# A change to a kernel

A Trainium2 kernel in Tile for eight cores. Each change is traced through the code before it is run; then its result is given, and at the end why.

## The reference

~~~python
import numpy as np
import jax
import jax.numpy as jnp
def _softmax(x, axis=-1):
    return jax.nn.softmax(x, axis=axis)
def _gelu(x):
    return jax.nn.gelu(x, approximate=True)
def _silu(x):
    return jax.nn.silu(x)
def _sigmoid(x):
    return jax.nn.sigmoid(x)
def _layernorm(x, axis=-1, eps=1e-05):
    m = jnp.mean(x, axis=axis, keepdims=True)
    v = jnp.var(x, axis=axis, keepdims=True)
    return (x - m) / jnp.sqrt(v + eps)
def _scatter_add(tgt, idx, src, axis=0):
    return tgt.at[idx].add(src)
def _segment_sum(src, seg, n):
    return jax.ops.segment_sum(src, seg, n)
kernel_name = 'mk_adj_preln_d2_adj_r2_f7a256'
def setup_float32(seed: int=0):
    np.random.seed(seed)
    _w = jnp.asarray
    def _rec_inputs():
        import jax
        import jax.numpy as jnp
        _gk = jax.random.key(0)
        x = 7.22e-05 + 1 * jax.random.normal(jax.random.fold_in(_gk, 1), (4096, 512), jnp.float32)
        _a = jax.random.bernoulli(jax.random.fold_in(_gk, 2), 0.00195312, (4096, 4096))
        _a = jnp.logical_or(_a, jnp.swapaxes(_a, -1, -2))
        _a = jnp.logical_or(_a, jnp.eye(4096, dtype=bool))
        _af = _a.astype(jnp.float32)
        adj = _af
        return (x, adj)
    x, adj = _rec_inputs()
    def _L0_gnn_setup():
        import jax, jax.numpy as jnp
        import numpy as np
        N = 4096
        D = 512
        key = jax.random.key(0)
        ks = jax.random.split(key, 13)
        w_scale = 1.0 / np.sqrt(D)
        inp = {'query': jax.random.normal(ks[0], (N, D), dtype=jnp.float32), 'key': jax.random.normal(ks[1], (N, D), dtype=jnp.float32), 'value': jax.random.normal(ks[2], (N, D), dtype=jnp.float32), 'adj_matrix': jax.random.randint(ks[3], (N, N), 0, 2).astype(jnp.float32), 'Wq': jax.random.normal(ks[4], (D, D), dtype=jnp.float32) * w_scale, 'bq': jax.random.normal(ks[5], (D,), dtype=jnp.float32) * 0.01, 'Wk': jax.random.normal(ks[6], (D, D), dtype=jnp.float32) * w_scale, 'bk': jax.random.normal(ks[7], (D,), dtype=jnp.float32) * 0.01, 'Wv': jax.random.normal(ks[8], (D, D), dtype=jnp.float32) * w_scale, 'bv': jax.random.normal(ks[9], (D,), dtype=jnp.float32) * 0.01, 'Wm': jax.random.normal(ks[10], (D, D), dtype=jnp.float32) * w_scale, 'bm': jax.random.normal(ks[11], (D,), dtype=jnp.float32) * 0.01}
        return inp
    _L0_gnn_all = _L0_gnn_setup()
    _L0_gnn_in = {k: v for k, v in _L0_gnn_all.items() if k in ('key', 'value', 'Wq', 'bq', 'Wk', 'bk', 'Wv', 'bv', 'Wm', 'bm')}
    del _L0_gnn_all
    def _L1_gnn_setup():
        import jax, jax.numpy as jnp
        import numpy as np
        N = 4096
        IN_FEATURES = 512
        OUT_FEATURES = 512
        key = jax.random.key(0)
        k_x, k_adj, k_w, k_b = jax.random.split(key, 4)
        x = jax.random.normal(k_x, (N, IN_FEATURES), dtype=jnp.float32)
        adj = jax.random.uniform(k_adj, (N, N), dtype=jnp.float32)
        stdv = 1.0 / np.sqrt(OUT_FEATURES)
        weight = jax.random.uniform(k_w, (IN_FEATURES, OUT_FEATURES), dtype=jnp.float32, minval=-stdv, maxval=stdv)
        bias = jax.random.uniform(k_b, (OUT_FEATURES,), dtype=jnp.float32, minval=-stdv, maxval=stdv)
        return {'x': x, 'adj': adj, 'weight': weight, 'bias': bias}
    _L1_gnn_all = _L1_gnn_setup()
    _L1_gnn_in = {k: v for k, v in _L1_gnn_all.items() if k in ('weight', 'bias')}
    del _L1_gnn_all
    return {'x': x, 'adj': adj, 'L0_gnn_key': _L0_gnn_in['key'], 'L0_gnn_value': _L0_gnn_in['value'], 'L0_gnn_Wq': _L0_gnn_in['Wq'], 'L0_gnn_bq': _L0_gnn_in['bq'], 'L0_gnn_Wk': _L0_gnn_in['Wk'], 'L0_gnn_bk': _L0_gnn_in['bk'], 'L0_gnn_Wv': _L0_gnn_in['Wv'], 'L0_gnn_bv': _L0_gnn_in['bv'], 'L0_gnn_Wm': _L0_gnn_in['Wm'], 'L0_gnn_bm': _L0_gnn_in['bm'], 'L1_gnn_weight': _L1_gnn_in['weight'], 'L1_gnn_bias': _L1_gnn_in['bias']}
def reference_float32(x, adj, L0_gnn_key, L0_gnn_value, L0_gnn_Wq, L0_gnn_bq, L0_gnn_Wk, L0_gnn_bk, L0_gnn_Wv, L0_gnn_bv, L0_gnn_Wm, L0_gnn_bm, L1_gnn_weight, L1_gnn_bias):
    import jax
    import jax.numpy as jnp
    def _L0_gnn_ref(query, key, value, adj_matrix, Wq, bq, Wk, bk, Wv, bv, Wm, bm):
        import jax, jax.numpy as jnp
        import numpy as np
        N = 4096
        D = 512
        q = query @ Wq.T + bq
        k = key @ Wk.T + bk
        v = value @ Wv.T + bv
        scale = q.shape[0] ** 0.5
        scores = jnp.einsum('nd,md->nm', q, k) / scale
        adj_scores = scores * adj_matrix
        adj_scores = jnp.where(jnp.abs(adj_scores) < 1e-05, -1000000000.0, adj_scores)
        prob = jax.nn.softmax(adj_scores, axis=-1)
        x = jnp.einsum('nm,md->nd', prob, v)
        return x @ Wm.T + bm
    def _L1_gnn_ref(x, adj, weight, bias):
        import jax, jax.numpy as jnp
        import numpy as np
        N = 4096
        IN_FEATURES = 512
        OUT_FEATURES = 512
        support = jnp.matmul(x, weight)
        output = jnp.matmul(adj, support)
        return output + bias
    h = jnp.maximum(_layernorm(x, axis=-1), 0.0)
    x = x + _L0_gnn_ref(h, L0_gnn_key, L0_gnn_value, adj, L0_gnn_Wq, L0_gnn_bq, L0_gnn_Wk, L0_gnn_bk, L0_gnn_Wv, L0_gnn_bv, L0_gnn_Wm, L0_gnn_bm)
    h = jnp.maximum(_layernorm(x, axis=-1), 0.0)
    x = x + _L1_gnn_ref(h, adj, L1_gnn_weight, L1_gnn_bias)
    return x
_drawn_inputs = setup_float32
def setup_float32(seed=0):
    import zlib
    import numpy as np
    out = dict(_drawn_inputs(seed))
    spreads = {}
    factors = {'L0_gnn_bq': 64.0,
     'L0_gnn_bk': 64.0,
     'L0_gnn_bv': 5.008,
     'L0_gnn_bm': 4.352,
     'L1_gnn_bias': 8.0}
    for name, (base, spread) in spreads.items():
        noise = np.random.default_rng([zlib.crc32(name.encode()), seed]).standard_normal(out[name].shape)
        drawn = base * np.exp(spread * noise) if base else spread * noise
        out[name] = jnp.asarray(drawn.astype(out[name].dtype))
    for name, factor in factors.items():
        out[name] = (out[name] * factor).astype(out[name].dtype)
    return out
def setup_inputs():
    return {k: jnp.asarray(v).astype(jnp.bfloat16) for k, v in setup_float32(0).items()}
def reference(**inputs):
    out = reference_float32(**{k: v.astype(jnp.float32) for k, v in inputs.items()})
    return jax.tree.map(lambda v: v.astype(jnp.bfloat16), out)
~~~

## The kernel

This version passes the check below. Lines that stand in the diff are not repeated here, as marked.

~~~python
from contextlib import ExitStack
import concourse.bass as bass
import concourse.tile as tile
from concourse import mybir
from concourse.masks import make_identity
# ... lines 6 to 21 stand in the diff
    out_d = outs[0]
    pid = nc.partition_id()
    def rows(ap):
        return ap.rearrange("(q r j) d -> q r j d", q=4, r=16, j=64)
    with (
        tc.tile_pool(name="const", bufs=1) as const,
        tc.tile_pool(name="big", bufs=1) as big,
        tc.psum_pool(name="psA", bufs=4) as psA,
        tc.psum_pool(name="psV", bufs=2) as psV,
        tc.psum_pool(name="psT", bufs=2) as psT,
# ... lines 32 to 53 stand in the diff
        def evac(out, in_):
            evac_n[0] += 1
            if evac_n[0] % 2:
# ... lines 57 to 161 stand in the diff
                    nc.tensor.transpose(
# ... lines 163 to 171 stand in the diff
                for k in range(4):
# ... lines 173 to 233 stand in the diff
                    av[:, bass.ds(pid * 2 + rr, 1), :, q * 1024 : q * 1024 + 1024].rearrange(
# ... lines 235 to 304 stand in the diff
            sl = work.tile([128, 512], BF, name="supl")
# ... lines 306 to 356 stand in the diff
~~~

## The check

Each version is built for the chip and then run in the instruction-level simulator with its race detector on. The run must end, and the outputs must be finite and agree with the reference within bounds. A version can fail by a data race, a semaphore race, a deadlock, NaN or inf, wrong values, a read of memory that it has not written, or a refusal by the build. The simulator fills memory that was never written with NaN and refuses most reads of bytes that still belong to an earlier tile. Tile gives a tile its slot at its first write; tiles of one tag take their slots in the order in which the code first writes them, while other ready work may be reordered; a deadlock over slots is found when the kernel is built.

## Change 1, to the kernel above

~~~diff
--- before.py
+++ after.py
@@ -6,16 +6,16 @@
 BF = mybir.dt.bfloat16
 F32 = mybir.dt.float32
 U32 = mybir.dt.uint32
+U16 = mybir.dt.uint16
 ALU = mybir.AluOpType
 ACT = mybir.ActivationFunctionType
 GROUPS = [list(range(8))]
 DOWN = 1e-9
 S0 = DOWN / 64.0
-EPS = 1.40625 * 2.0**-47
-assert EPS < 1e-5 * DOWN < EPS + 2.0**-54
+THR = 1e-5 * DOWN
 def input_shard_spec():
     cores = ("core_a", "core_b", "hbm")
-    return {"L0_gnn_key": (cores, None), "L0_gnn_Wk": (None, cores), "L0_gnn_Wm": (cores, None)}
+    return {"L0_gnn_Wm": (cores, None)}
 def kernel(tc, ins, outs):
     nc = tc.nc
     x_d, adj_d = ins["x"], ins["adj"]
@@ -32,22 +32,23 @@
         ExitStack() as ctx,
     ):
         ctx.enter_context(tc.manual_schedule(engines={mybir.EngineType.PE, mybir.EngineType.SP}))
-        keyT = big.tile([128, 8, 2048], BF, name="keyT", offset=0)
-        VW = [big.tile([128, 8, 512], BF, name=f"VW{s}", offset=32768 + s * 8192) for s in range(4)]
+        keyT = [big.tile([128, 8, 512], BF, name=f"keyT{q}", offset=q * 8192) for q in range(4)]
+        val = [big.tile([128, 8, 2, 512], BF, name=f"val{h}", offset=32768 + h * 16384) for h in range(2)]
+        warm = const.tile([128, 512], BF, name="lb")
+        nc.vector.memset(warm[:], 0.0)
         ident = const.tile([128, 128], BF, name="ident")
         make_identity(nc, ident[:])
         ones = const.tile([1, 128], BF, name="ones")
         nc.gpsimd.memset(ones[:], 1.0)
-        mhalf = const.tile([128, 1], F32, name="mhalf")
+        mhalf = const.tile([128, 4], F32, name="mhalf")
         nc.gpsimd.memset(mhalf[:], -0.5)
         qkT = const.tile([128, 4, 512], BF, name="qkT")
         xb = const.tile([128, 4, 512], BF, name="xb")
-        xf = const.tile([128, 4, 512], BF, name="xf")
-        lb = const.tile([128, 512], BF, name="lb")
         wl = const.tile([128, 4, 512], BF, name="wl")
+        W2g = const.tile([128, 8, 320], BF, name="W2g")
+        brow = const.tile([1, 1024], BF, name="brow")
         c_s = const.tile([128, 4], F32, name="c_s")
         bqk_s = const.tile([128, 4], F32, name="bqk_s")
-        u_b = const.tile([128, 4], BF, name="u_b")
         def mm(ps, lhsT, rhs, start, stop):
             nc.tensor.matmul(ps, lhsT, rhs, start=start, stop=stop)
         evac_n = [0]
@@ -57,105 +58,122 @@
                 nc.scalar.copy(out, in_)
             else:
                 nc.vector.tensor_copy(out, in_)
-        def layernorm_relu(pool, xin, h_out):
-            st = pool.tile([128, 6], F32, name="ln_st")
-            nc.vector.bn_stats(st[:], xin)
-            mv = pool.tile([128, 2], F32, name="ln_mv")
-            nc.vector.bn_aggr(mv[:], st[:])
-            ve = pool.tile([128, 1], F32, name="ln_ve")
-            nc.vector.tensor_scalar(ve[:], mv[:, 1:2], 1e-5, None, ALU.add)
-            rs = pool.tile([128, 1], F32, name="ln_rs")
-            nc.gpsimd.tensor_tensor(rs[:], ve[:], mhalf[:], ALU.pow)
-            nm = pool.tile([128, 1], F32, name="ln_nm")
-            nc.vector.scalar_tensor_tensor(nm[:], mv[:, 0:1], -1.0, rs[:], ALU.mult, ALU.mult)
-            nc.scalar.activation(h_out, xin, ACT.Relu, bias=nm[:], scale=rs[:])
+        def transposes(src):
+            ps = psT.tile([128, 512], BF, name="tp")
+            for a in range(4):
+                nc.tensor.transpose(ps[:, a * 128 : a * 128 + 128], src[:, a * 128 : a * 128 + 128], ident[:])
+            return ps
         work = ctx.enter_context(tc.tile_pool(name="work", bufs=2))
-        wqp = ctx.enter_context(tc.tile_pool(name="wqp", bufs=6))
         av = rows(adj_d)
         def load_adj(t):
             rr, par = divmod(t, 2)
-            a = work.tile([128, 4096], BF, name="adj")
+            a = work.tile([128, 4096], BF, name="adj", bufs=3)
+            if t == 1:
+                nc.gpsimd.tensor_copy(a[0:1, 0:2], kTl[3][0:1, 0:2])
             for q in range(4):
                 nc.sync.dma_start(
                     a[q * 32 : q * 32 + 32, :],
                     av[q, bass.ds(pid * 2 + rr, 1), :, :].rearrange("r (j u) m -> j u (r m)", u=2)[:, par, :],
                 )
             return a
-        with (
-            tc.tile_pool(name="head", bufs=1) as hp,
-            tc.tile_pool(name="hwork", bufs=2) as hw,
-        ):
-            Mg = hp.tile([128, 8, 320], BF, name="Mg")
-            W2g = hp.tile([128, 8, 320], BF, name="W2g")
-            with tc.collective(
-                replica_groups=GROUPS, shared_outs=[Mg[:], W2g[:], keyT[:]] + [v[:] for v in VW], sems=7
-            ) as cc:
-                kt = hp.tile([128, 4, 512], BF, name="kt")
-                nc.sync.dma_start(kt[:], ins["L0_gnn_key"].rearrange("(a p) d -> p a d", p=128))
+        def load_val(engine, h):
+            v = rows(ins["L0_gnn_value"])
+            for q in range(4):
+                engine.dma_start(
+                    val[h][q * 32 : q * 32 + 32, :, :, :].rearrange("p r u d -> p r (u d)"),
+                    v[q, 8 * h : 8 * h + 8, :, :].rearrange("r (j u) d -> j r (u d)", u=2),
+                )
+        with tc.tile_pool(name="head", bufs=1) as hp:
+            with tc.collective(replica_groups=GROUPS, shared_outs=[k[:] for k in keyT] + [W2g[:]], sems=5) as cc:
+                kt = hp.tile([128, 1, 4, 512], BF, name="kt")
+                nc.sync.dma_start(
+                    kt[:], ins["L0_gnn_key"].rearrange("(q i k) d -> k i q d", q=4, i=8)[:, bass.ds(pid, 1), :, :]
+                )
                 wq = hp.tile([128, 4, 512], BF, name="wq")
-                wk = hp.tile([128, 4, 64], BF, name="wk")
+                wk = hp.tile([128, 4, 512], BF, name="wk")
                 wv = hp.tile([128, 4, 512], BF, name="wv")
                 wm = hp.tile([64, 512], BF, name="wm")
-                nc.scalar.dma_start(wk[:], ins["L0_gnn_Wk"].rearrange("(p k) d -> p k d", p=128))
-                nc.scalar.dma_start(wq[:], ins["L0_gnn_Wq"].rearrange("(p k) d -> p k d", p=128))
+                for w_, n in ((wq, "L0_gnn_Wq"), (wk, "L0_gnn_Wk"), (wv, "L0_gnn_Wv")):
+                    nc.scalar.dma_start(w_[:], ins[n].rearrange("(p k) d -> p k d", p=128))
                 vecs = hp.tile([128, 3, 4], BF, name="vecs")
                 for n, b in enumerate(["L0_gnn_bq", "L0_gnn_bk", "L0_gnn_bv"]):
                     nc.gpsimd.dma_start(vecs[:, n, :], ins[b].rearrange("(p k) -> p k", p=128))
-                brow = hp.tile([1, 1024], BF, name="brow")
                 nc.gpsimd.dma_start(brow[:, 0:512], ins["L0_gnn_bm"].rearrange("(a p) -> a p", a=1))
                 nc.gpsimd.dma_start(brow[:, 512:1024], ins["L1_gnn_bias"].rearrange("(a p) -> a p", a=1))
-                xt = hp.tile([128, 2, 1024], BF, name="xt")
-                vt = hp.tile([128, 2, 1024], BF, name="vt")
-                for dst, src in ((xt, x_d), (vt, ins["L0_gnn_value"])):
-                    v = rows(src)
-                    for q in range(4):
-                        nc.sync.dma_start(
-                            dst[q * 32 : q * 32 + 32, :, :],
-                            v[q, bass.ds(pid * 2, 2), :, :].rearrange("r (j u) d -> j r (u d)", u=2),
+                xv = rows(x_d)
+                for q in range(4):
+                    nc.sync.dma_start(
+                        xb[q * 32 : q * 32 + 32, :, :].rearrange("p (r u) d -> p r (u d)", u=2),
+                        xv[q, bass.ds(pid * 2, 2), :, :].rearrange("r (j u) d -> j r (u d)", u=2),
+                    )
+                nc.sync.dma_start(wm[:], ins["L0_gnn_Wm"][:, :])
+                adjs = [load_adj(0)]
+                def bcast(sem, dst, src):
+                    inc = cc.remote_dma_broadcast_einops(dst, src, remote_sem=cc.sems[sem], repeat="R p f -> S p R f")
+                    cc.wait_inc(cc.sems[sem], inc, acquire=[dst])
+                ps = psA.tile([128, 512], F32, name="sc")
+                for k in range(8):
+                    mm(ps[:], warm[:, 0:128], warm[:], True, True)
+                kTl = []
+                for q in range(4):
+                    ps = transposes(kt[:, 0, q, :])
+                    k_ = hp.tile([128, 512], BF, name=f"kTl{q}")
+                    evac(k_[:], ps[:])
+                    bcast(q, keyT[q][:], k_[:])
+                    kTl.append(k_)
+                st = hp.tile([128, 4, 6], F32, name="st")
+                mv = hp.tile([128, 4, 2], F32, name="mv")
+                for t in range(4):
+                    nc.vector.bn_stats(st[:, t, :], xb[:, t, :])
+                for t in range(4):
+                    nc.vector.bn_aggr(mv[:, t, :], st[:, t, :])
+                ve = hp.tile([128, 4], F32, name="ve")
+                nc.vector.tensor_scalar(ve[:], mv[:, :, 1], 1e-5, None, ALU.add)
+                rs = hp.tile([128, 4], F32, name="rs")
+                nc.gpsimd.tensor_tensor(rs[:], ve[:], mhalf[:], ALU.pow)
+                nm = hp.tile([128, 4], F32, name="nm")
+                nc.vector.scalar_tensor_tensor(nm[:], mv[:, :, 0], -1.0, rs[:], ALU.mult, ALU.mult)
+                h = []
+                for t in range(4):
+                    h_ = hp.tile([128, 512], BF, name=f"h{t}")
+                    if t % 2:
+                        nc.scalar.activation(h_[:], xb[:, t, :], ACT.Relu, bias=nm[:, t : t + 1], scale=rs[:, t : t + 1])
+                    else:
+                        nc.vector.tensor_scalar(
+                            h_[:], xb[:, t, :], rs[:, t : t + 1], nm[:, t : t + 1], ALU.mult, ALU.add
                         )
-                    if dst is xt:
-                        nc.sync.dma_start(wm[:], ins["L0_gnn_Wm"][:, :])
-                        nc.sync.dma_start(wv[:], ins["L0_gnn_Wv"].rearrange("(p k) d -> p k d", p=128))
-                xtv = xt[:].rearrange("p r (u d) -> p (r u) d", u=2)
-                vtv = vt[:].rearrange("p r (u d) -> p (r u) d", u=2)
-                adjs = [load_adj(0), load_adj(1)]
-                def bcast(sem, dst, src):
-                    return cc.remote_dma_broadcast_einops(dst, src, remote_sem=cc.sems[sem], repeat="R p f -> S p R f")
-                kTl = hp.tile([128, 4, 512], BF, name="kTl")
-                kinc = 0
-                for db in range(4):
-                    ps = psT.tile([128, 512], BF, name="tp")
+                    h.append(h_)
+                M = hp.tile([128, 4, 512], BF, name="M")
+                for a in range(4):
+                    ps = psA.tile([128, 512], F32, name="sc")
+                    for k in range(4):
+                        mm(ps[:], wq[:, k, a * 128 : a * 128 + 128], wk[:, k, :], k == 0, k == 3)
+                    evac(M[:, a, :], ps[:])
+                u_b = hp.tile([128, 4], BF, name="u_b")
+                psu = psV.tile([128, 512], F32, name="pv")
+                for g, w_ in ((0, wk), (1, wq)):
                     for a in range(4):
-                        nc.tensor.transpose(ps[:, a * 128 : a * 128 + 128], kt[:, a, db * 128 : db * 128 + 128], ident[:])
-                    evac(kTl[:, db, :], ps[:])
-                kinc = bcast(0, keyT[:], kTl[:].rearrange("p a b -> p (a b)"))
-                ml = hp.tile([128, 320], BF, name="ml")
-                nc.gpsimd.memset(ml[:, 256:320], 0.0)
-                ps = psA.tile([128, 512], F32, name="sc")
-                for a in range(4):
-                    for k in range(4):
-                        mm(ps[:, a * 64 : a * 64 + 64], wq[:, k, a * 128 : a * 128 + 128], wk[:, k, :], k == 0, k == 3)
-                for k in range(4):
-                    mm(ps[0:1, 256:320], vecs[:, 0, k : k + 1], wk[:, k, :], k == 0, k == 3)
-                nc.vector.tensor_copy(ml[:, 0:256], ps[:, 0:256])
-                nc.vector.tensor_copy(ml[0:1, 256:320], ps[0:1, 256:320])
-                inc = bcast(1, Mg[:], ml[:])
-                cc.wait_inc(cc.sems[1], inc, acquire=[Mg[:]])
-                bB = hp.tile([128, 8, 128], BF, name="bB")
-                nc.vector.tensor_copy(bB[:, 0:4, :], vecs[:, 0, :].unsqueeze(2).to_broadcast([128, 4, 128]))
-                psu = psV.tile([128, 512], F32, name="pv")
-                for a in range(4):
-                    for k in range(4):
-                        mm(psu[:, a : a + 1], wq[:, k, a * 128 : a * 128 + 128], vecs[:, 1, k : k + 1], k == 0, k == 3)
-                nc.vector.tensor_copy(u_b[:], psu[:, 0:4])
+                        for k in range(4):
+                            mm(
+                                psu[:, g * 4 + a : g * 4 + a + 1],
+                                w_[:, k, a * 128 : a * 128 + 128],
+                                vecs[:, g, k : k + 1],
+                                k == 0,
+                                k == 3,
+                            )
+                nc.vector.tensor_scalar(bqk_s[:], psu[:, 0:4], S0, None, ALU.mult)
+                nc.vector.tensor_copy(u_b[:], psu[:, 4:8])
+                bB = hp.tile([128, 4, 128], BF, name="bB")
+                nc.vector.tensor_copy(bB[:], vecs[:, 0, :].unsqueeze(2).to_broadcast([128, 4, 128]))
                 hT = hp.tile([128, 4, 512], BF, name="hT")
                 for t in range(4):
-                    h = hw.tile([128, 512], BF, name="h")
-                    layernorm_relu(hw, xtv[:, t, :], h[:])
-                    ps = psT.tile([128, 512], BF, name="tp")
-                    for a in range(4):
-                        nc.tensor.transpose(ps[:, a * 128 : a * 128 + 128], h[:, a * 128 : a * 128 + 128], ident[:])
-                    evac(hT[:, :, t * 128 : t * 128 + 128], ps[:].rearrange("p (a n) -> p a n", a=4))
+                    ps = transposes(h[t][:])
+                    dst = hT[:, :, t * 128 : t * 128 + 128]
+                    src = ps[:].rearrange("p (a n) -> p a n", a=4)
+                    if t % 2:
+                        nc.scalar.activation(dst, src, ACT.Relu)
+                    else:
+                        nc.vector.tensor_scalar(dst, src, 0.0, None, ALU.max)
                 wmT = hp.tile([128, 4, 64], BF, name="wmT")
                 ps = psT.tile([128, 512], BF, name="tp")
                 for k in range(4):
@@ -163,9 +181,24 @@
                         ps[:, k * 64 : k * 64 + 64], wm[:].rearrange("o (p k) -> o p k", k=4)[:, :, k], ident[0:64, 0:64]
                     )
                 nc.vector.tensor_copy(wmT[:], ps[:, 0:256].rearrange("p (k o) -> p k o", k=4))
+                for kb in range(4):
+                    ps = psA.tile([128, 512], F32, name="sc")
+                    for a in range(4):
+                        mm(ps[:], M[:, a, kb * 128 : kb * 128 + 128], hT[:, a, :], a == 0, a == 3)
+                    if kb % 2:
+                        nc.vector.tensor_scalar(qkT[:, kb, :], ps[:], S0, bqk_s[:, kb : kb + 1], ALU.mult, ALU.add)
+                    else:
+                        nc.scalar.activation(qkT[:, kb, :], ps[:], ACT.Identity, bias=bqk_s[:, kb : kb + 1], scale=S0)
+                psc = psV.tile([128, 512], F32, name="pv")
+                for t in range(4):
+                    for a in range(4):
+                        mm(psc[:, t : t + 1], hT[:, a, t * 128 : t * 128 + 128], u_b[:, a : a + 1], a == 0, False)
+                    for k in range(4):
+                        mm(psc[:, t : t + 1], bB[:, k, :], vecs[:, 1, k : k + 1], False, k == 3)
+                nc.vector.tensor_scalar(c_s[:], psc[:, 0:4], S0, None, ALU.mult)
                 w2l = hp.tile([128, 320], BF, name="w2l")
                 nc.gpsimd.memset(w2l[:, 256:320], 0.0)
-                ps = psA.tile([128, 512], F32, name="sc")
+                ps = psV.tile([128, 512], F32, name="pv")
                 for a in range(4):
                     for k in range(4):
                         mm(ps[:, a * 64 : a * 64 + 64], wv[:, k, a * 128 : a * 128 + 128], wmT[:, k, :], k == 0, k == 3)
@@ -173,61 +206,19 @@
                     mm(ps[0:1, 256:320], vecs[:, 2, k : k + 1], wmT[:, k, :], k == 0, k == 3)
                 nc.vector.tensor_copy(w2l[:, 0:256], ps[:, 0:256])
                 nc.vector.tensor_copy(w2l[0:1, 256:320], ps[0:1, 256:320])
-                inc = bcast(2, W2g[:], w2l[:])
-                cc.wait_inc(cc.sems[2], inc, acquire=[W2g[:]])
-                M = hp.tile([128, 4, 512], BF, name="M")
-                nc.vector.tensor_copy(
-                    M[:].rearrange("p a (R c) -> p R a c", R=8), Mg[:, :, 0:256].rearrange("p R (a c) -> p R a c", a=4)
-                )
-                bqrow = hp.tile([1, 512], BF, name="bqrow")
-                nc.vector.tensor_copy(bqrow[:].rearrange("p (R c) -> p R c", R=8), Mg[0:1, :, 256:320])
-                psu = psV.tile([128, 512], F32, name="pv")
-                for kb in range(4):
-                    mm(psu[:, kb : kb + 1], bqrow[:, kb * 128 : kb * 128 + 128], ones[:, 0:1], True, True)
-                nc.vector.tensor_scalar(bqk_s[:], psu[:, 0:4], S0, None, ALU.mult)
-                for kb in range(4):
-                    ps = psA.tile([128, 512], F32, name="sc")
-                    for a in range(4):
-                        mm(ps[:], M[:, a, kb * 128 : kb * 128 + 128], hT[:, a, :], a == 0, a == 3)
-                    nc.scalar.activation(qkT[:, kb, :], ps[:], ACT.Identity, bias=bqk_s[:, kb : kb + 1], scale=S0)
-                psc = psV.tile([128, 512], F32, name="pv")
-                for t in range(4):
-                    for a in range(4):
-                        mm(psc[:, t : t + 1], hT[:, a, t * 128 : t * 128 + 128], u_b[:, a : a + 1], a == 0, False)
-                    for k in range(4):
-                        mm(psc[:, t : t + 1], bB[:, k, :], vecs[:, 1, k : k + 1], False, k == 3)
-                nc.vector.tensor_scalar(c_s[:], psc[:, 0:4], S0, None, ALU.mult)
-                vwl = hp.tile([128, 4, 512], BF, name="vwl")
-                for s in range(4):
-                    ps = psT.tile([128, 512], BF, name="tp")
-                    for a in range(4):
-                        nc.tensor.transpose(ps[:, a * 128 : a * 128 + 128], vtv[:, s, a * 128 : a * 128 + 128], ident[:])
-                    vTt = hw.tile([128, 512], BF, name="vTt")
-                    evac(vTt[:], ps[:])
-                    ps2 = psA.tile([128, 512], F32, name="sc")
-                    for a in range(4):
-                        mm(ps2[:], vTt[:, a * 128 : a * 128 + 128], W2g[:, :, a * 64 : a * 64 + 64], a == 0, a == 3)
-                    evac(vwl[:, s, :], ps2[:])
-                    bcast(3 + s, VW[s][:], vwl[:, s, :])
-                cc.wait_inc(cc.sems[0], kinc, acquire=[keyT[:]])
-                for s in range(4):
-                    cc.wait_inc(cc.sems[3 + s], kinc, acquire=[VW[s][:]])
-                ps = psV.tile([128, 512], F32, name="pv")
-                mm(ps[:], ones[:], W2g[0:1, :, 256:320], True, False)
-                mm(ps[:], ones[:], brow[:, 0:512], False, True)
-                for t in range(4):
-                    nc.vector.tensor_tensor(xb[:, t, :], ps[:], xtv[:, t, :], ALU.add)
-                ps = psV.tile([128, 512], F32, name="pv")
-                mm(ps[:], ones[:], brow[:, 512:1024], True, True)
-                nc.vector.tensor_copy(lb[:], ps[:])
-                nc.sync.dma_start(wl[:], ins["L1_gnn_weight"].rearrange("(k p) d -> p k d", p=128))
+                bcast(4, W2g[:], w2l[:])
+                adjs.append(load_adj(1))
+                nc.gpsimd.tensor_copy(val[0][0:1, 0, 0, 0:2], kTl[3][0:1, 0:2])
+                load_val(nc.gpsimd, 0)
+                adjs.append(load_adj(2))
         mid = ctx.enter_context(tc.tile_pool(name="mid", bufs=1, reuse_waits="tile"))
+        PTs = [mid.tile([128, 4, 1024], BF, name=f"PT{t}") for t in range(2)]
         SUP = [mid.tile([128, 8, 512], BF, name=f"sup{t}") for t in range(2)]
         adjT = [mid.tile([128, 16, 4, 64], BF, name=f"adjT{t}") for t in range(2)]
-        PTs = [mid.tile([128, 4, 1024], BF, name=f"PT{t}") for t in range(2)]
-        def transpose_adj(t, dst):
+        lb = warm
+        def load_adjq(t):
             rr, par = divmod(t, 2)
-            a = work.tile([128, 4, 1024], BF, name="adjq", bufs=1)
+            a = work.tile([128, 4, 1024], BF, name="adj", bufs=3)
             for q in range(4):
                 nc.sync.dma_start(
                     a[q * 32 : q * 32 + 32, :, :],
@@ -235,70 +226,106 @@
                         "b r (j u) m -> j u b (r m)", u=2
                     )[:, par],
                 )
+            return a
+        def transpose_adj(a, dst):
             d = dst[:].rearrange("p r b f -> p r (b f)").bitcast(U32).rearrange("p r (b n) -> p r b n", b=4)
             for bn in range(4):
                 nc.vector.transpose(d[:, :, bn, :], a[:, bn, :].bitcast(U32).rearrange("p (r j) -> p r j", r=16))
-        def scores(t, hook=None):
+        chains = []
+        def tick():
+            for c in list(chains):
+                c[0] -= 1
+                if c[0] == 0:
+                    try:
+                        c[0] = next(c[1])
+                    except StopIteration:
+                        chains.remove(c)
+        mx, w = {}, {}
+        def scores(t, q):
             a = adjs[t]
-            mx = work.tile([128, 4], F32, name="mx")
-            w = []
-            for q in range(4):
-                if hook and q == 3:
-                    hook()
-                t1 = work.tile([128, 1024], BF, name="t1")
-                for c2 in range(2):
-                    c = 2 * q + c2
-                    ps = psA.tile([128, 512], F32, name="sc")
-                    for kb in range(4):
-                        mm(ps[:], qkT[:, kb, t * 128 : t * 128 + 128], keyT[:, c, kb * 512 : kb * 512 + 512], kb == 0, kb == 3)
-                    nc.scalar.activation(t1[:, c2 * 512 : c2 * 512 + 512], ps[:], ACT.Identity, bias=c_s[:, t : t + 1])
-                wq_ = wqp.tile([128, 1024], BF, name="w")
-                nc.vector.tensor_tensor(wq_[:], t1[:], a[:, q * 1024 : q * 1024 + 1024], ALU.mult)
-                mk = work.tile([128, 1024], BF, name="mk", bufs=1)
-                nc.vector.tensor_scalar(mk[:], wq_[:], -EPS, EPS, ALU.max, ALU.min)
-                nc.vector.tensor_tensor(mk[:], mk[:], wq_[:], ALU.is_equal)
-                nc.vector.tensor_tensor_reduce(
-                    wq_[:], wq_[:], mk[:], 1.0 / DOWN, -3.0e38, ALU.subtract, ALU.max, mx[:, q : q + 1]
-                )
-                w.append(wq_)
+            if q == 0:
+                mx[t] = work.tile([128, 4], F32, name="mx")
+                w[t] = []
+            t1 = work.tile([128, 1024], BF, name="t1")
+            for c in range(2):
+                ps = psA.tile([128, 512], F32, name="sc")
+                for kb in range(4):
+                    mm(
+                        ps[:],
+                        qkT[:, kb, t * 128 : t * 128 + 128],
+                        keyT[q][:, 4 * c : 4 * c + 4, kb * 128 : kb * 128 + 128],
+                        kb == 0,
+                        kb == 3,
+                    )
+                nc.scalar.activation(t1[:, c * 512 : c * 512 + 512], ps[:], ACT.Identity, bias=c_s[:, t : t + 1])
+            w_ = work.tile([128, 1024], BF, name="w", bufs=6)
+            nc.vector.tensor_tensor(w_[:], t1[:], a[:, q * 1024 : q * 1024 + 1024], ALU.mult)
+            mk = work.tile([128, 1024], BF, name="mk")
+            if q % 2:
+                nc.scalar.activation(mk[:], w_[:], ACT.Abs)
+            else:
+                nc.vector.tensor_scalar(mk[:].bitcast(U16), w_[:].bitcast(U16), 0x7FFF, None, ALU.bitwise_and)
+            nc.vector.tensor_scalar(mk[:], mk[:], THR, None, ALU.is_lt)
+            nc.vector.tensor_tensor_reduce(
+                w_[:], w_[:], mk[:], 1.0 / DOWN, -3.0e38, ALU.subtract, ALU.max, mx[t][:, q : q + 1]
+            )
+            w[t].append(w_)
+        def softmax(t):
             nmx = work.tile([128, 1], F32, name="nmx")
-            nc.vector.tensor_reduce(nmx[:], mx[:], mybir.AxisListType.X, ALU.max, negate=True)
-            if t + 2 < 4:
-                adjs.append(load_adj(t + 2))
+            nc.vector.tensor_reduce(nmx[:], mx[t][:], mybir.AxisListType.X, ALU.max, negate=True)
             ds = work.tile([128, 4], F32, name="ds")
             PT = PTs[t % 2]
             for q in range(4):
-                nc.scalar.activation(w[q][:], w[q][:], ACT.Exp, bias=nmx[:], accum_out=ds[:, q : q + 1])
+                nc.scalar.activation(w[t][q][:], w[t][q][:], ACT.Exp, bias=nmx[:], accum_out=ds[:, q : q + 1])
                 tp = work.tile([128, 512], U32, name="tpq", bufs=3)
                 nc.vector.transpose(
-                    tp[:].rearrange("p (n r) -> p r n", r=16), w[q][:].bitcast(U32).rearrange("p (r j) -> p r j", r=16)
+                    tp[:].rearrange("p (n r) -> p r n", r=16), w[t][q][:].bitcast(U32).rearrange("p (r j) -> p r j", r=16)
                 )
                 for bn in range(4):
                     nc.sync.dma_start(PT[q * 32 : q * 32 + 32, bn, :].bitcast(U32), tp[bn * 32 : bn * 32 + 32, :])
             return PT, ds
-        def attend(t, PT, ds):
-            ps = psV.tile([128, 512], F32, name="pv")
+        pv_ps = {}
+        def attend(t, PT, k):
+            if k == 0:
+                pv_ps[t] = psV.tile([128, 512], F32, name="pv")
             P4 = PT[:].rearrange("p b (n r u) -> p (b n) r u", r=16, u=2)
-            for s in range(4):
-                rr, u = divmod(s, 2)
-                for R in range(8):
-                    mm(ps[:], P4[:, :, 2 * R + rr, u], VW[s][:, R, :], s == 0 and R == 0, s == 3 and R == 7)
+            for i in range(8 * k, 8 * k + 8):
+                r, u = divmod(i, 2)
+                mm(pv_ps[t][:], P4[:, :, r, u], val[r // 8][:, r % 8, u, :], i == 0, i == 31)
+        def chain(t, ds, cc, sem, dst):
             den = work.tile([128, 1], F32, name="den")
             nc.vector.tensor_reduce(den[:], ds[:], mybir.AxisListType.X, ALU.add)
             rden = work.tile([128, 1], F32, name="rden")
             nc.vector.reciprocal(rden[:], den[:])
-            x1 = work.tile([128, 512], F32, name="x1")
-            nc.vector.scalar_tensor_tensor(x1[:], ps[:], rden[:], xb[:, t, :], ALU.mult, ALU.add)
-            h2 = work.tile([128, 512], BF, name="h2")
-            layernorm_relu(work, x1[:], h2[:])
-            nc.gpsimd.tensor_tensor(xf[:, t, :], x1[:], lb[:], ALU.add)
-            return h2
-        def support(cc, sem, dst, h2):
-            pt = psT.tile([128, 512], BF, name="tp")
+            o = work.tile([128, 512], BF, name="o", bufs=1)
+            nc.scalar.activation(o[:], pv_ps[t][:], ACT.Copy, scale=rden[:])
+            yield 1
+            pt = transposes(o[:])
+            oT = work.tile([128, 512], BF, name="oT", bufs=1)
+            nc.scalar.copy(oT[:], pt[:])
+            yield 1
+            ps = psV.tile([128, 512], F32, name="pv")
             for a in range(4):
-                nc.tensor.transpose(pt[:, a * 128 : a * 128 + 128], h2[:, a * 128 : a * 128 + 128], ident[:])
-            h2T = work.tile([128, 512], BF, name="h2T")
+                mm(ps[:], oT[:, a * 128 : a * 128 + 128], W2g[:, :, a * 64 : a * 64 + 64], a == 0, a == 3)
+            x1 = work.tile([128, 512], F32, name="x1", bufs=1)
+            nc.vector.tensor_tensor(x1[:], ps[:], xb[:, t, :], ALU.add)
+            st = work.tile([128, 6], F32, name="ln_st")
+            nc.vector.bn_stats(st[:], x1[:])
+            mv = work.tile([128, 2], F32, name="ln_mv")
+            nc.vector.bn_aggr(mv[:], st[:])
+            ve = work.tile([128, 1], F32, name="ln_ve")
+            nc.vector.tensor_scalar(ve[:], mv[:, 1:2], 1e-5, None, ALU.add)
+            rs = work.tile([128, 1], F32, name="ln_rs")
+            nc.gpsimd.tensor_tensor(rs[:], ve[:], mhalf[:, 0:1], ALU.pow)
+            nm = work.tile([128, 1], F32, name="ln_nm")
+            nc.vector.scalar_tensor_tensor(nm[:], mv[:, 0:1], -1.0, rs[:], ALU.mult, ALU.mult)
+            h2 = work.tile([128, 512], BF, name="h2", bufs=1)
+            nc.scalar.activation(h2[:], x1[:], ACT.Relu, bias=nm[:], scale=rs[:])
+            yield 2
+            pt = transposes(h2[:])
+            h2T = work.tile([128, 512], BF, name="h2T", bufs=1)
             nc.scalar.copy(h2T[:], pt[:])
+            yield 1
             ps2 = psV.tile([128, 512], F32, name="pv")
             for a in range(4):
                 mm(ps2[:], h2T[:, a * 128 : a * 128 + 128], wl[:, a, :], a == 0, a == 3)
@@ -306,51 +333,94 @@
             nc.scalar.copy(sl[:], ps2[:])
             inc = cc.remote_dma_broadcast_einops(dst[:], sl[:], remote_sem=sem, repeat="R p f -> S p R f")
             cc.wait_inc(sem, inc, acquire=[dst[:]])
+            nc.gpsimd.tensor_tensor(xb[:, t, :], x1[:], lb[:], ALU.add)
+        def start_chain(*args):
+            c = chain(*args)
+            chains.append([next(c), c])
         def gather(t, n, first, last):
             rr, u = divmod(t, 2)
             v = adjT[n][:].rearrange("p r b (n u) -> p r (b n) u", u=2)
             for R in range(8):
                 mm(acc[n][:], v[:, 2 * R + rr, :, u], SUP[t][:, R, :], first and R == 0, last and R == 7)
         with tc.collective(replica_groups=GROUPS, shared_outs=[SUP[0][:], SUP[1][:]], sems=2) as cc:
-            s0 = scores(0)
-            s1 = scores(1)
-            transpose_adj(0, adjT[0])
-            h20 = attend(0, *s0)
-            s2 = scores(2, lambda: support(cc, cc.sems[0], SUP[0], h20))
-            transpose_adj(1, adjT[1])
-            h21 = attend(1, *s1)
-            s3 = scores(3, lambda: support(cc, cc.sems[1], SUP[1], h21))
+            for q in range(4):
+                scores(0, q)
+            s0 = softmax(0)
+            load_val(nc.sync, 1)
+            for q in range(4):
+                scores(1, q)
+                if q == 2:
+                    bb = work.tile([128, 512], BF, name="bb", bufs=1)
+                    ps = psV.tile([128, 512], F32, name="pv")
+                    mm(ps[:], ones[:], W2g[0:1, :, 256:320], True, False)
+                    mm(ps[:], ones[:], brow[:, 0:512], False, True)
+                    nc.scalar.copy(bb[:], ps[:])
+                    ps = psV.tile([128, 512], F32, name="pv")
+                    mm(ps[:], ones[:], brow[:, 512:1024], True, True)
+                    nc.scalar.copy(lb[:], ps[:])
+                    for t in range(4):
+                        nc.gpsimd.tensor_tensor(xb[:, t, :], xb[:, t, :], bb[:], ALU.add)
+            aq0 = load_adjq(0)
+            nc.sync.dma_start(wl[:], ins["L1_gnn_weight"].rearrange("(k p) d -> p k d", p=128))
+            s1 = softmax(1)
+            adjs.append(load_adj(3))
+            scores(2, 0)
+            scores(2, 1)
+            attend(0, s0[0], 0)
+            scores(2, 2)
+            attend(0, s0[0], 1)
+            scores(2, 3)
+            s2 = softmax(2)
+            aq1 = load_adjq(1)
+            transpose_adj(aq0, adjT[0])
+            attend(0, s0[0], 2)
+            attend(0, s0[0], 3)
+            start_chain(0, s0[1], cc, cc.sems[0], SUP[0])
+            for q in range(4):
+                scores(3, q)
+                tick()
+                attend(1, s1[0], q)
+                tick()
+            s3 = softmax(3)
+            transpose_adj(aq1, adjT[1])
+            start_chain(1, s1[1], cc, cc.sems[1], SUP[1])
+            for k in range(4):
+                attend(2, s2[0], k)
+                tick()
+            acc = [psA.tile([128, 512], F32, name="sc") for _ in range(4)]
+            gather(0, 0, True, False)
+            tick()
+            assert not chains
         for t in (2, 3):
             SUP.append(big.tile([128, 8, 512], BF, name=f"sup{t}", offset=(t - 2) * 8192))
             adjT.append(big.tile([128, 16, 4, 64], BF, name=f"adjT{t}", offset=t * 8192))
-        FIN = big.tile([128, 8, 2048], BF, name="FIN", offset=32768)
-        fl = work.tile([128, 4, 512], BF, name="fl", bufs=1)
+        for t in (2, 3):
+            transpose_adj(load_adjq(t), adjT[t])
+        FIN = [big.tile([128, 8, 512], BF, name=f"fin{n}", offset=32768 + n * 8192) for n in range(4)]
         with tc.collective(replica_groups=GROUPS, shared_outs=[SUP[2][:], SUP[3][:]], sems=2) as cc:
-            h22 = attend(2, *s2)
-            transpose_adj(2, adjT[2])
-            transpose_adj(3, adjT[3])
-            acc = [psA.tile([128, 512], F32, name="sc") for _ in range(4)]
+            start_chain(2, s2[1], cc, cc.sems[0], SUP[2])
+            for k in range(4):
+                attend(3, s3[0], k)
+                tick()
+            start_chain(3, s3[1], cc, cc.sems[1], SUP[3])
+            for t in range(2):
+                for n in range(4):
+                    if t or n:
+                        gather(t, n, t == 0, False)
+                        tick()
+            assert not chains
+        ov = rows(out_d)
+        with tc.collective(replica_groups=GROUPS, shared_outs=[f[:] for f in FIN], sems=4) as cc:
             for n in range(4):
-                if n == 3:
-                    support(cc, cc.sems[0], SUP[2], h22)
-                gather(0, n, True, False)
-            h23 = attend(3, *s3)
+                gather(2, n, False, False)
             for n in range(4):
-                if n == 3:
-                    support(cc, cc.sems[1], SUP[3], h23)
-                gather(1, n, False, False)
-        gather(2, 0, False, False)
-        gather(2, 1, False, False)
-        for n in range(4):
-            if n > 1:
-                gather(2, n, False, False)
-            gather(3, n, False, True)
-            nc.vector.tensor_tensor(fl[:, n, :], acc[n][:], xf[:, n, :], ALU.add)
-        with tc.collective(replica_groups=GROUPS, shared_outs=[FIN[:]], sems=1) as cc:
-            inc = cc.remote_dma_broadcast_einops(
-                FIN[:], fl[:].rearrange("p a b -> p (a b)"), remote_sem=cc.sems[0], repeat="R p f -> S p R f"
-            )
-            cc.wait_inc(cc.sems[0], inc, acquire=[FIN[:]])
-        ov = rows(out_d).rearrange("q r (j u) d -> q j r (u d)", u=2)
-        for q in range(4):
-            nc.sync.dma_start(ov[q], FIN[q * 32 : q * 32 + 32, :, :].rearrange("p R (r f) -> p (R r) f", r=2))
+                gather(3, n, False, True)
+                nc.vector.tensor_tensor(xb[:, n, :], acc[n][:], xb[:, n, :], ALU.add)
+                inc = cc.remote_dma_broadcast_einops(
+                    FIN[n][:], xb[:, n, :], remote_sem=cc.sems[n], repeat="R p f -> S p R f"
+                )
+                cc.wait_inc(cc.sems[n], inc, acquire=[FIN[n][:]])
+                rr, par = divmod(n, 2)
+                on = ov.rearrange("q (R r) (j u) d -> r u q j R d", r=2, u=2)[rr, par]
+                for q in range(4):
+                    nc.sync.dma_start(on[q], FIN[n][q * 32 : q * 32 + 32, :, :])
~~~

### Trace

**Step 1. Hunks in order.**
- Header: `EPS` becomes `THR`, `U16` is added, and only `L0_gnn_Wm` stays sharded.
- Const: `keyT` becomes four 8 KiB tiles at 0 to 32 KiB. `val` takes 32 to 64 KiB. `W2g` and `brow` move to const, and `warm` doubles as `lb`.
- Head: tag "adj" gets bufs=3. M is built locally, there are five semaphores, and `load_val` and gating copies are new.
- Mid: PTs, SUP and adjT are kept. adjq moves into tag "adj".
- Loops: `scores`, `softmax`, `attend` and `chain` are split and interleaved by `tick`.
- Tail: FIN becomes four tiles with four semaphores, and `xb` takes over from `xf`/`fl`.

**Step 2. keyT layout.** Does key order match the adjacency columns? `kt` holds rows q*1024 + pid*128 + k. `transposes(kt[:, 0, q, :])` leaves block a as [d, key]. After the broadcast, `keyT[q][:, R, kb*128 : ...]` holds keys q*1024 + R*128 + k. Score half c reads R = 4c..4c+3, which is 512 columns from q*1024 + c*512. The mask reads `a[:, q * 1024 : ...]`, so the orders agree.

**Step 3. M, bqk_s, c_s.** M[a, b] is Wq^T Wk over o = (p k). Both operands use `"(p k) d -> p k d"`, so the contraction matches. For g=0, `w_`=wk with bq gives Wk^T bq, the per-column offset of qk. For g=1, wq with bk gives u. `psu` holds eight single-column groups, each completed before the next starts. A later start clears bits and not data (the Trainium skill, PSUM page), so finished columns survive. Nothing is wrong here.

**Step 4. Masking operands.** `mk[:].bitcast(U16)` with `0x7FFF` clears the sign of bf16, and the odd-q path uses ACT.Abs. Then `is_lt` THR yields 0 or 1. The subtraction times 1/DOWN gives s or s - 1e9. Both operands are SBUF tiles written just before, so the mask has the reference's meaning.

**Step 5. Tag "adj", 3 slots.** First writes come in this order: adj0, adj1, adj2, aq0, adj3, aq1, aq2, aq3.
- aq0 needs adj0 gone, and scores(0) is emitted earlier.
- adj3 needs adj1 gone, and scores(1) precedes it.
- aq1 needs adj2 gone, and scores(2,3) precedes it.
- aq2 needs aq0, read by `transpose_adj(aq0, adjT[0])`.
- aq3 needs adj3, read by scores(3).

Every reader precedes the dependent load in the code, so no cycle appears on SP.

**Step 6. Tag "w", 6 slots.** scores(0) takes four and scores(1) takes two. The third of scores(1) needs `w[0][0]`, last read by the transpose in softmax(0), which is emitted before scores(1). For t=2, the four tiles follow softmax(1). This closes.

**Step 7. psV, 2 slots.** During scores(3), `pv_ps[1]` stays live from attend(1,0) to start_chain(1). Chain 0 takes `ps`, frees it after x1, then takes `ps2`. At most one chain tile is live beside `pv_ps[1]`, and slots come from a free pool, so the second slot serves both in turn. The same count holds for chain 1 beside `pv_ps[2]`, and for chain 2 beside `pv_ps[3]`. psA holds four `acc` tiles only after the last scores tile, so it fits.

**Step 8. PTs, two fixed tiles.** Who writes `PTs[0]` and who reads it, in code order? `softmax` picks `PT = PTs[t % 2]`, so t=0 and t=2 share one tile, allocated once in `mid`. This is not a rotating tag, so no new slot separates them. The emission is:
- `s0 = softmax(0)` writes PTs[0] with tile 0's exponentials.
- `s1 = softmax(1)` writes PTs[1].
- `attend(0, s0[0], 0)` reads i = 0..7, r = 0..3.
- `attend(0, s0[0], 1)` reads i = 8..15, r = 4..7.
- `s2 = softmax(2)` issues 16 DMAs into `PT[q * 32 : q * 32 + 32, bn, :]`, covering all 128 partitions and all 4 x 1024 columns of PTs[0].
- `attend(0, s0[0], 2)` reads i = 16..23, r = 8..11.
- `attend(0, s0[0], 3)` reads i = 24..31, r = 12..15.

`s0[0]` is the same object as PTs[0]. Tile orders accesses by the traced program: softmax(2)'s writes wait for the first two attends, and the last two attends wait for softmax(2)'s writes. Nothing races. The last 16 matmuls of tile 0 therefore use tile 2's exponentials.

**Step 9. Does that matter numerically?** The denominator for tile 0 comes from `s0[1]`, the `ds` of tile 0. Each row has roughly 17 neighbours, and r = 8..15 covers half of the keys. So about half of each row's weighted values belong to another row's neighbours, and the numerator no longer matches its denominator. All 128 rows of tile 0 on every core are hit, a quarter of the output rows. Their x1 feeds layernorm and `support`, and the gathers then spread the error to every row with such a neighbour. The values remain finite, since the exponentials are bounded by their own row maximum. The size is of the order of the attention term itself, well beyond bf16 rounding.

**Step 10. Does the pair t=1, t=3 do the same?** `attend(1, s1[0], q)` for q = 0..3 sits inside the loop before `s3 = softmax(3)`. All four reads precede the overwrite. Likewise, attend(2) reads PTs[0] with tile 2's content, and attend(3) reads PTs[1]. Only tile 0 is damaged.

**Step 11. Remaining places.**
- `lb = warm`: the warm matmuls precede `nc.scalar.copy(lb[:], ps[:])`, and the chains read it later.
- `xb` gains `bb` before chain 0 reads it, then becomes x1 + lb, then the output.
- SUP[2], SUP[3] and adjT[2], adjT[3] lie on keyT, last read in scores(3). FIN lies on val, last read in attend(3). Both are emitted after those reads, and remote writes sit inside a new collective. How that collective's entry is synchronised is not printed.
- Chains: chain 0 yields 1, 1, 2, 1 and needs five ticks, with eight available. Chain 1 needs five ticks, from four attends and gather(0,0). Chain 3 has seven gather ticks. The asserts hold.
- Space: const is about 21 KiB, big 64, work about 60, mid 48, so roughly 193 KiB against about 208 KiB usable. It fits.

**Step 12. Weighing.** The overwrite of PTs[0] between attend(0,1) and attend(0,2) occurs on every schedule and is ordered, so the race detector has nothing to report. No build refusal or cycle was found ahead of it. The forecast is finite but wrong values. The remaining doubt is an unseen builder check or a loose tolerance.

Verdict before the run: it gives wrong values (chance of passing: 5 in 100).

### Result

The version gave wrong values.

~~~text
AssertionError: relative error 5.785170e-02 > 2e-2
assert 0.05785170255078206 < 0.02
~~~

## Trying a fix

Step 8 found it: `s2 = softmax(2)` refills `PTs[0]` before `attend(0, s0[0], 2)` and `attend(0, s0[0], 3)`. Steps 9 and 10 confine this to tile 0; 0.0578 against 2e-2 is that finite error. Both attends must precede the refill.

~~~diff
--- before.py
+++ after.py
@@ -371,9 +371,9 @@
             attend(0, s0[0], 1)
             scores(2, 3)
+            attend(0, s0[0], 2)
+            attend(0, s0[0], 3)
             s2 = softmax(2)
             aq1 = load_adjq(1)
             transpose_adj(aq0, adjT[0])
-            attend(0, s0[0], 2)
-            attend(0, s0[0], 3)
             start_chain(0, s0[1], cc, cc.sems[0], SUP[0])
             for q in range(4):
~~~

All 32 matmuls of tile 0 now read its own exponentials, and the writes of `softmax(2)` wait for them. The orders on PE and SP stay the same. The SP copies gain a wait on `attend(0, s0[0], 3)`, which needs only `PTs[0]` as `softmax(0)` filled it and `val[1]`, both issued earlier, so no cycle appears. No tile is added. A second numeric error hidden behind the first remains the main risk. Chance of passing: 91 in 100.

The patched version passed the check.

The pass confirms the cause, and the patch cures it: each read of tile 0 precedes the refill. It was not run on a chip. It gives up no overlap of `softmax(2)`'s copies into `PTs[0]` with the last two attends: before the patch those attends waited for the copies, and now the copies wait for them. The forecast's "needs only" leaves out PE order: `attend(0, s0[0], 3)` also follows `scores(2, 3)`, whose operands need no later SP copy.

## Why change 1 failed

The rule comes from the code: a tile allocated once holds whatever the program wrote last, and dependencies are kept in program order. Before the change, the whole of `attend(0, *s0)` stood ahead of `scores(2, ...)`, and with it ahead of the refill of `PTs[0]`. A chip would compute the same wrong sum (not run), since the order is part of the program.

The trace in hindsight. The trace's forecast was right. Step 8 decided it by listing the writes and reads of `PTs[0]` in code order; step 9 followed the result to finite wrong values, and step 10 cleared the pair of tiles 1 and 3.

Recounted and holding: 16 DMAs per `softmax`; r = 8..15 for the late half; five ticks per chain, with eight, five and seven available where stated; about 193 KiB of SBUF.

The first result settles that the build completes without a slot deadlock. The patched version's pass settles, for this check only, the mask, layout and chain doubts of steps 2 to 7. Step 11 left the entry synchronisation of the new collectives open as not printed; a simulator pass does not settle it for a chip.

To carry over. When a change splits a consumer into parts and interleaves them with later producers, list every part's read against each rewrite of a buffer chosen by an index such as `t % 2`; a dependency tracker orders those accesses as written and cannot flag the wrong order.
